# A change to a kernel

A Trainium2 kernel in raw Bass. Each change is traced through the code before it is run; then its result is given, and at the end why.

## The inputs

From the reference program:

~~~python
kernel_name = 'mk_lm_tower_d4_tok_ids256_r4_a9d2ee'
~~~

The reference program's inputs, by name, type and shape:

~~~text
x: int32 [16, 256]
L0_tok_emb: float32 [50257, 64]
L0_tok_W: float32 [64, 64, 9]
L0_tok_b: float32 [64]
L0_attn_Wq: float32 [64, 64]
L0_attn_Wkv: float32 [128, 64]
L0_attn_Wproj: float32 [64, 64]
L0_attn_bproj: float32 [64]
L0_ffn_route_id: int32 [64]
L0_ffn_Wi: float32 [128, 64]
L0_ffn_bi: float32 [128]
L0_ffn_Wr: float32 [2, 16, 128, 128]
L0_ffn_br: float32 [2, 16, 128]
L0_ffn_Ws: float32 [2, 1, 128, 128]
L0_ffn_bs: float32 [2, 1, 128]
L0_ffn_Wo: float32 [64, 128]
L0_ffn_bo: float32 [64]
L1_attn_Wq: float32 [64, 64]
L1_attn_bq: float32 [64]
L1_attn_Wk: float32 [64, 64]
L1_attn_bk: float32 [64]
L1_attn_Wv: float32 [64, 64]
L1_attn_bv: float32 [64]
L1_attn_Wl: float32 [64, 64]
L1_attn_bl: float32 [64]
L1_attn_gamma: float32 [64]
L1_attn_beta: float32 [64]
L1_ffn_gamma: float32 [64]
L1_ffn_beta: float32 [64]
L1_ffn_Wr: float32 [64, 8]
L1_ffn_br: float32 [8]
L1_ffn_W1: float32 [8, 64, 128]
L1_ffn_b1: float32 [8, 128]
L1_ffn_W2: float32 [8, 128, 64]
L1_ffn_b2: float32 [8, 64]
L2_attn_W_Q: float32 [256, 64]
L2_attn_W_K: float32 [64, 64]
L2_attn_W_V: float32 [64, 64]
L2_attn_wq: float32 [4, 64]
L2_attn_wk: float32 [64]
L2_attn_wv: float32 [64]
L2_attn_Wg0: float32 [64, 128]
L2_attn_bg0: float32 [64]
L2_attn_Wg1: float32 [64, 128]
L2_attn_bg1: float32 [64]
L2_attn_Wout: float32 [64, 128]
L2_attn_bout: float32 [64]
L2_ffn_router_w: float32 [8, 64]
L2_ffn_w1: float32 [8, 64, 64]
L2_ffn_b1: float32 [8, 64]
L2_ffn_w2: float32 [8, 64, 64]
L2_ffn_b2: float32 [8, 64]
L3_attn_h0: float32 [64, 64, 1]
L3_attn_numerators: float32 [2, 64, 64, 8]
L3_attn_denumerator: float32 [64, 64, 8]
L3_ffn_attention_mask: float32 [8, 1, 1, 1024]
L3_ffn_wr: float32 [64, 1]
L3_ffn_br: float32 [1]
L3_ffn_w1: float32 [64, 256]
L3_ffn_b1: float32 [256]
L3_ffn_w2: float32 [256, 64]
L3_ffn_b2: float32 [64]
~~~

## The kernel

This version passes the check below. Parts that the changes do not touch are left out, as marked.

~~~python
from contextlib import ExitStack
import concourse.bass as bass
from concourse import mybir
F32 = mybir.dt.float32
BF16 = mybir.dt.bfloat16
I32 = mybir.dt.int32
ALU = mybir.AluOpType
ACT = mybir.ActivationFunctionType
AX = mybir.AxisListType.X
P = 128
B, T, D = 16, 256, 64
CHUNKS = B // 2
U = T // P
G4 = 2 * U
CW = G4 * D
W = 4
ITERS = CHUNKS // W
# ... lines 18 to 23 left out
def bcast(ap, axis, n):
    ap = ap.unsqueeze(axis)
    shape = list(ap.shape)
    shape[axis] = n
    return ap.broadcast_to(shape)
# ... lines 29 to 42 left out
def staircase(engine, stages, depth, then=None):
# ... lines 44 to 57 left out
        nc.tensor.transpose(bank[:, 0:P], C["ident"], C["ident"])
class NormBuffers:
    def __init__(self, nc, ctx, prefix):
        def buf(name, shape):
            return ctx.enter_context(nc.sbuf_tensor(f"{prefix}_{name}", shape, F32))
        n = W * G4
        self.st = buf("halves", [P, n, 6])
        self.gap, self.mean, self.var, self.rstd = (buf(x, [P, n]) for x in ("gap", "mean", "var", "rstd"))
        self.xc, self.xn = buf("xc", [P, W, G4, D]), buf("xn", [P, W, G4, D])
class Norm:
    def __init__(self, nc, prefix, buffers):
        self.S = semaphores(nc, prefix, NORM_SEMAPHORES)
        self.st, self.gap, self.mean, self.var, self.rstd, self.xc, self.xn = (
            buffers.st, buffers.gap, buffers.mean, buffers.var, buffers.rstd, buffers.xc, buffers.xn)
        self.prepared, self.centre_only = False, False
        self.gain, self.eps = 1.0, EPS
def norm_stats(nc, v, S, x_of, N, it):
# ... lines 75 to 80 left out
    nc.vector.tensor_tensor(N.gap[:], mean_e, mean_o, ALU.subtract).then_inc(S["norm_sums"], 1)
    nc.vector.tensor_tensor(N.mean[:], mean_e, mean_o, ALU.add).then_inc(S["norm_sums"], 1)
# ... lines 83 to 85 left out
    nc.vector.tensor_scalar(N.mean[:], N.mean[:], 0.5, None, ALU.mult).then_inc(S["norm_scaled"], 1)
# ... lines 87 to 89 left out
def norm_rstd(nc, pool, S, C, N, it):
    pool.wait_ge(S["norm_var"], it + 1)
    nc.gpsimd.tensor_tensor(N.rstd[:], N.var[:], C.minus_half[:], ALU.pow).then_inc(S["norm_rstd"], 1)
def norm_centre(nc, v, S, x_of, N, xc):
    for w in range(W):
        nc.vector.tensor_tensor(xc[:, w], x_of(w), bcast(N.mean[:, w * G4:(w + 1) * G4], 2, D), ALU.subtract)\
            .then_inc(S["norm_centred"], 1)
def norm_apply(nc, v, S, x_of, N, xc, xn, it):
    norm_centre(nc, v, S, x_of, N, xc)
    for w in range(W):
        v.wait_ge(S["norm_centred"], it * W + w + 1)
# ... lines 101 to 113 stand in the diff
    norm_rstd(nc, pool, C.next_norm.S, C, C.next_norm, 0)
def token_convolution(nc, H, PS, C, dram):
    with ExitStack() as ctx:
        S = semaphores(nc, "tok",
                        "ids windows_read winT_low winT_high winT_ps0 winT_ps1 winT2_low winT2_high "
                        "tailT yT_ps yT y_ps h_new")
        sb = lambda name, shape, dt=F32: ctx.enter_context(nc.sbuf_tensor(name, shape, dt))
        ids = sb("tok_ids", [P, CHUNKS * G4], I32)
# ... lines 122 to 139 left out
        def _(pool):
            pool.wait_ge(S["ids"], 16)
            for it in range(ITERS):
                for w in range(W):
                    if it * W + w >= slots:
                        pool.wait_ge(S["windows_read"], it * W + w - slots + 1)
                    for g in range(G4):
                        at = (it * W + w) * G4 + g
                        nc.gpsimd.indirect_dma_start(
                            win[:, (it * W + w) % slots, g, :], None, dram["emb"],
                            bass.IndirectOffsetOnAxis(ap=ids[:, at:at + 1], axis=0)).then_inc(gathered[it * W + w], 16)
            prepare_next_rstd(nc, pool, C)
        @block.tensor
        def _(pe):
            ident = C["ident"]
            pe.wait_ge(C.sem("base"), C.count("base"))
            for it in range(ITERS):
                for r in range(KC // 2):
                    for w in range(W):
                        if r == 0:
                            pe.wait_ge(gathered[it * W + w], 16 * G4)
# ... lines 161 to 197 left out
        def _(act):
            with act.Fori(0, ITERS) as it:
                for w in range(W):
                    act.wait_ge(S["winT_ps0"], it * W + w + 1)
                    nc.scalar.copy(winT[:, w, 1, :], PS[w][:, 1, :]).then_inc(S["winT_high"], 1)
                for w in range(W):
                    act.wait_ge(S["winT_ps1"], it * W + w + 1)
                    nc.scalar.copy(winT[:, w, 3, :], PS[w][:, 1, :]).then_inc(S["winT2_high"], 1)
                for w in range(W):
                    act.wait_ge(S["windows_read"], it * W + w + 1)
                    nc.scalar.copy(tailT[:, w], PS[w][:, 0, 0:U * P]).then_inc(S["tailT"], 1)
                for w in range(W):
                    act.wait_ge(S["yT_ps"], it * W + w + 1)
                    nc.scalar.copy(yT[:, w, :], PS[w][:, 1, 0:U * P]).then_inc(S["yT"], 1)
# ... lines 212 to 232 left out
def linear_attention(nc, H, PS, C, dram):
    with ExitStack() as ctx:
        S = semaphores(nc, "lin",
                        "ones qk_ps neg expneg qk ctx_ps cm attn_ps den inv aT proj_ps proj h_new xT_ps xT v_ps "
                        "v1")
        sb = lambda name, shape, dt=F32: ctx.enter_context(nc.sbuf_tensor("lin_" + name, shape, dt))
        N, xc, xn = C.norm, C.norm.xc, C.norm.xn
# ... lines 240 to 249 left out
        hx = lambda it: (lambda w: groups(chunk_of(H, it, w)))
# ... lines 251 to 268 left out
        def _(v):
# ... lines 270 to 291 left out
            def invert(it, w):
                v.wait_ge(S["den"], it * W + w + 1)
                nc.vector.reciprocal(inv[:, w], num[:, w]).then_inc(S["inv"], 1)
# ... lines 295 to 335 left out
        def _(pe):
            ident = C["ident"]
# ... lines 338 to 384 left out
SEGS = 2 * T // SEG
RW = 2 * HID + 2
class Experts:
    def __init__(self, nc, ctx, dram):
# ... lines 389 to 394 left out
        self.bias = ctx.enter_context(nc.sbuf_tensor("rff_bias", [P, CHUNKS, 2, SEGS], F32))
# ... lines 396 to 414 left out
def routed_ffn(nc, H, PS, C, dram):
    with ExitStack() as ctx:
        S = semaphores(nc, "rff",
                        "h_new z0_ps z1_ps z0 z1 o_ps xT_ps xT hid_ps h0 h1 h2 oT_ps oT")
        sb = lambda name, shape, dt=F32: ctx.enter_context(nc.sbuf_tensor("rff_" + name, shape, dt))
        N, xc, xn = C.norm, C.norm.xc, C.norm.xn
        S.update(N.S)
        bias = C.experts.bias
# ... lines 423 to 427 left out
        hx = lambda it: (lambda w: groups(chunk_of(H, it, w)))
# ... lines 429 to 473 left out
        def _(act):
            act.wait_ge(C.sem("early"), C.count("early"))
            with act.Fori(0, ITERS) as it:
                for w in range(W):
                    act.wait_ge(S["xT_ps"], it * W + w + 1)
                    nc.scalar.copy(xT[:, w], PS[w][:, 0, 0:U * P]).then_inc(S["xT"], 1)
                for w in range(W):
                    act.wait_ge(S["hid_ps"], (it * W + w) * 2 + 2)
                    nc.scalar.activation(hT[0][:, w].rearrange("p (h n) -> p h n", h=2), PS[w][:, :, 0:T], ACT.Relu,
                                         bias=C["rff_bi"]).then_inc(S["h0"], 1)
                for w in range(W):
                    act.wait_ge(S["z0"], it * W + w + 1)
                    nc.scalar.activation(hT[1][:, w], hT[1][:, w], ACT.Relu).then_inc(S["h1"], 1)
                for w in range(W):
                    act.wait_ge(S["z1"], it * W + w + 1)
                    nc.scalar.activation(hT[2][:, w], hT[2][:, w], ACT.Relu).then_inc(S["h2"], 1)
# ... lines 490 to 494 left out
        def _(pe):
            ident = C["ident"]
            first = C["rff_wi"]
            pe.wait_ge(C.sem("early"), C.count("early"))
            for it in range(ITERS):
                for w in range(W):
                    pe.wait_ge(S["normed"], it * W + w + 1)
# ... lines 502 to 537 left out
def batchnorm_attention(nc, H, PS, C, dram):
    with ExitStack() as ctx:
        S = semaphores(nc, "bna",
                        "zeros h_plus_x bn_var bn_rstd v_ps v score_ps top bound probT_ps probT_low inv out_ps "
                        "scaled attn FT no_sum lower_sum halves aggregated sum1_ps sum1_moved sum2 sum2_ps spread_ps "
                        "bn_mean bn_gap bn_spread bn_gain centred y_ps h_new xT_ps xT qk_ps qk prob probT_high aT_ps aT attnT_ps y")
        sb = lambda name, shape, dt=F32: ctx.enter_context(nc.sbuf_tensor("bna_" + name, shape, dt))
        N, xc, xn = C.norm, C.norm.xc, C.norm.xn
# ... lines 546 to 552 left out
        prob = sb("prob", [P, W, 4, T])
        probT = sb("probT", [P, W, 2, 2 * T])
        aT = sb("aT", [P, W, T])
# ... lines 556 to 562 stand in the diff
        both = sb("both", [P, 2])
        mean, var, gain = sb("bn_mean", [P, 1]), sb("bn_var", [P, 1]), sb("bn_gain", [P, 1])
        gap, shift = sb("bn_gap", [P, 1]), sb("bn_shift", [P, 1])
        block = ctx.enter_context(nc.Block())
        hx = lambda it: (lambda w: groups(chunk_of(H, it, w)))
        TOKENS = B * T
        lower, upper = slice(0, D), slice(D, P)
        y_banks = [PS[0][:, 1, 0:CW], PS[1][:, 0, 0:CW], PS[1][:, 1, 0:CW]]
# ... lines 571 to 575 left out
        def _(pool):
            nc.gpsimd.memset(q[:], 0.0).then_inc(S["zeros"], 1)
            nc.gpsimd.memset(v[:], 0.0).then_inc(S["zeros"], 1)
            def add_x(it):
                for w in range(W):
                    pool.wait_ge(S["normed"], it * W + w + 1)
                    x = hx(it)(w)
                    nc.gpsimd.tensor_tensor(x, x, xn[:, w], ALU.add).then_inc(S["h_plus_x"], 1)
# ... lines 584 to 593 left out
        def _(vec):
            vec.wait_ge(S["zeros"], 2)
            vec.wait_ge(C.sem("early"), C.count("early"))
            def add_bv(it, w):
                vec.wait_ge(S["v_ps"], it * W + w + 1)
                ps = PS[w][:, 1, 0:CW].rearrange("p (u h f) -> p u h f", u=U, h=2)
# ... lines 600 to 614 left out
            def scale_rows(it, w):
                vec.wait_ge(S["inv"], it * W + w + 1)
                vec.wait_ge(S["out_ps"], it * W + w + 1)
                nc.vector.tensor_tensor(scaled[:, w].rearrange("p (u h) f -> p u h f", u=U),
                                        PS[w][:, 1, 0:CW].rearrange("p (u h f) -> p u h f", u=U, h=2),
                                        bcast(inv[:, w].rearrange("p (h u) -> p u h", h=2), 3, D), ALU.mult)\
                    .then_inc(S["scaled"], 1)
            def add_bl(it, w):
                vec.wait_ge(S["scaled"], it * W + w + 1)
                nc.vector.tensor_tensor(attn[:, w], scaled[:, w], bcast(C["bna_bl"], 1, G4), ALU.add)\
                    .then_inc(S["attn"], 1)
            def channel_sums(it, w):
                c, of = it * W + w, FT[:, bass.ds(it * (W * T) + w * T, T)]
                vec.wait_ge(S["FT"], c + 1)
# ... lines 629 to 635 stand in the diff
                      (6, channel_sums)]
            nc.vector.memset(running[:, 0:1], 0.0).then_inc(S["lower_sum"], 1)
            def then(it, ahead, n):
                if ahead and n == 4:
                    norm_stats(nc, vec, S, hx(it + 1), N, it + 1)
                if ahead and n == 5:
                    vec.wait_ge(S["h_plus_x"], it * W + W)
                    norm_apply(nc, vec, S, hx(it + 1), N, xc, xn, it + 1)
            if not N.prepared:
                norm_stats(nc, vec, S, hx(0), N, 0)
                norm_apply(nc, vec, S, hx(0), N, xc, xn, 0)
            staircase(vec, stages, 7, then)
# ... lines 648 to 654 stand in the diff
            vec.wait_ge(S["spread_ps"], 1)
            nc.vector.tensor_scalar(gap[:], PS[0][:, 0, 4:5], 0.5, None, ALU.mult).then_inc(S["bn_gap"], 1)
            nc.vector.tensor_scalar(var[:], PS[0][:, 0, 3:4], 0.5, EPS, ALU.mult, ALU.add).then_inc(S["bn_spread"], 1)
# ... lines 658 to 662 left out
            nc.vector.tensor_scalar(mean[:], PS[0][:, 0, 1:2], 1.0 / TOKENS, None, ALU.mult).then_inc(S["bn_mean"], 1)
            vec.wait_ge(S["bn_mean"], 1)
            nc.vector.tensor_tensor(shift[:], shift[:], mean[:], ALU.subtract).then_inc(S["bn_mean"], 1)
# ... lines 666 to 678 left out
            for c in range(CHUNKS):
                at = slice(c * CW, (c + 1) * CW)
                vec.wait_ge(S["y_ps"], c + 1)
                nc.vector.tensor_tensor(H[:, at], H[:, at], y_banks[c % 3], ALU.add).then_inc(S["h_new"], 1)
# ... lines 683 to 689 left out
        def _(act):
            act.wait_ge(S["zeros"], 2)
            act.wait_ge(C.sem("early"), C.count("early"))
            def copy_xT(it, w):
                act.wait_ge(S["xT_ps"], it * W + w + 1)
                nc.scalar.copy(xT[:, w], PS[w][:, 0, 0:U * P]).then_inc(S["xT"], 1)
            def add_bqk(it, w):
                act.wait_ge(S["qk_ps"], it * W + w + 1)
                for half in range(2):
                    rows = slice(half * D, (half + 1) * D)
                    nc.scalar.activation(q[rows, w, half, :], PS[w][rows, 0, 0:T], ACT.Identity,
                                         bias=C["bna_bq"][rows, :])
# ... lines 702 to 710 left out
            def copy_probT(it, w):
                act.wait_ge(S["probT_ps"], it * W + w + 1)
                nc.scalar.copy(probT[:, w, 1, :], PS[w][:, 1, :]).then_inc(S["probT_high"], 1)
            def copy_aT(it, w):
                act.wait_ge(S["aT_ps"], it * W + w + 1)
                nc.scalar.copy(aT[:, w], PS[w][:, 0, 0:T]).then_inc(S["aT"], 1)
            def copy_FT(it, w):
                act.wait_ge(S["attnT_ps"], it * W + w + 1)
                nc.scalar.copy(FT[:, bass.ds(it * (W * T) + w * T, T)], PS[w][:, 0, 0:T]).then_inc(S["FT"], 1)
            stages = [(6, copy_FT), (4, copy_aT), (3, copy_probT), (2, exponentials), (1, add_bqk), (0, copy_xT)]
# ... lines 721 to 737 stand in the diff
            pe.wait_ge(C.sem("base"), C.count("base"))
            pe.wait_ge(C.sem("early"), C.count("early"))
            def turn_x(it, w):
                pe.wait_ge(S["normed"], it * W + w + 1)
                if later(it):
                    pe.wait_ge(S["FT"], it * W + (w + 1 - W))
                for u in range(U):
                    ins = nc.tensor.transpose(PS[w][:, 0, u * P:(u + 1) * P],
                                              xn[:, w, 2 * u:2 * u + 2, :].rearrange("p g f -> p (g f)"), ident)
# ... lines 747 to 797 left out
            halves = C["bna_halves"].rearrange("p (k n) -> p k n", k=3)
            def spectra(s):
                for k in range(2):
                    C.filter.transform(pe, C, s, k, [PS[2 + k][:, c, :] for c in range(2)])
            pe.wait_ge(S["FT"], CHUNKS)
# ... lines 803 to 807 left out
            nc.tensor.matmul(PS[0][:, 0, 1:2], halves[upper, 1, :], total1[upper, :], start=True, stop=True)\
                .then_inc(S["sum2_ps"], 1)
            pe.wait_ge(S["aggregated"], 1)
            nc.tensor.matmul(PS[0][:, 0, 2:4], halves[:, 0, :], both[:], start=True, stop=True)
            nc.tensor.matmul(PS[0][:, 0, 4:5], halves[:, 2, :], both[:, 0:1], start=True, stop=True)\
                .then_inc(S["spread_ps"], 1)
            spectra(1)
            for c in range(CHUNKS):
                pe.wait_ge(S["y"], c + 1)
                if c >= 3:
# ... lines 818 to 827 stand in the diff
PAIR = 2 * T
NP = CHUNKS // 2
class GateBuffers:
    def __init__(self, sb):
        small, wide = [P, W * G4], [P, W * G4, E8]
# ... lines 833 to 838 left out
        self.nc, self.v, self.S, self.t = nc, v, S, t
# ... lines 840 to 870 left out
        self.stats, self.apply, self.turn, self.copy, self.logits, self.gate, self.parts, self.expand = (
            stats, apply, turn, copy, logits, gate, parts, expand)
# ... lines 873 to 876 left out
def gelu_moe(nc, H, PS, C, dram, pre, hid, again):
# ... lines 878 to 880 left out
    with ExitStack() as ctx:
        S = semaphores(nc, pre,
                       "y_ps h_plus_x h_new gw_read yT b2_split b2 logit_ps exp gate parts parts_zero identb "
                       "gT_ps gT gelu gate_ps gw sel xT_ps xT hid_ps")
        sb = lambda name, shape, dt=F32: ctx.enter_context(nc.sbuf_tensor(f"{pre}_{name}", shape, dt))
        N, xc, xn = C.norm, C.norm.xc, C.norm.xn
# ... lines 887 to 889 left out
        parts = sb("parts", [P, W * 2, D // (U * E8), U * E8], BF16)
# ... lines 891 to 893 left out
        identb = sb("identb", [P, P], BF16)
        b2b, b2r = sb("b2b", [P, PARTS, D], BF16), [sb(f"b2r{k}", [P, D]) for k in range(2)]
        g = sb("g", [P, 2, 2, PAIR])
# ... lines 897 to 903 stand in the diff
        pair_of = lambda ap, pair: ap[:, pair * PAIR:(pair + 1) * PAIR]
        banks = [PS[k // 2][:, k % 2, :] for k in range(2 * W)]
        hid_bank, gate_bank, y_bank, ahead_bank = banks[0:3], banks[3:5], banks[5:7], banks[7]
        ahead_logits = ahead_bank[:, 0:W * G4 * E8]
        lane = lambda half, n=D: slice(half * D, half * D + n)
        steps = [(pair, s) for pair in range(NP) for s in range(SL)]
        n_round = len(steps) // ITERS
        @block.sync
        def _(sp):
            C.load(sp, "win" if again else "rat")
        @block.gpsimd
        def _(pool):
            nc.gpsimd.memset(parts[:], 0.0).then_inc(S["parts_zero"], 1)
            def add_x(it):
                for w in range(W):
# ... lines 919 to 937 stand in the diff
            gating = Gating(nc, v, S, C["prio"], t)
            def gate_logits(it):
                v.wait_ge(S["logit_ps"], it + 1)
                gating.first(it, ahead_logits.rearrange("p (g e) -> p g e", e=E8), bcast(C[pre + "_br"], 1, W * G4))
            def split_gates(it):
                w = t.w[:].rearrange("p (n u) e -> p n (u e)", u=U)
                split(S["parts"], it * 5, w, [parts[:, :, k, :] for k in range(PARTS)], rest)
            def split(ready, n0, src, out, tmp):
                nc.vector.tensor_copy(out[0], src).then_inc(ready, 1)
                v.wait_ge(ready, n0 + 1)
                nc.vector.tensor_tensor(tmp[0][:], src, out[0], ALU.subtract).then_inc(ready, 1)
# ... lines 949 to 951 left out
                nc.vector.tensor_tensor(tmp[1][:], tmp[0][:], out[1], ALU.subtract).then_inc(ready, 1)
                v.wait_ge(ready, n0 + 4)
                nc.vector.tensor_copy(out[2], tmp[1][:]).then_inc(ready, 1)
            def expand(it, k):
                v.wait_ge(S["gT_ps"], it + 1)
                for w in (2 * k, 2 * k + 1):
                    c = it * W + w
                    nc.vector.tensor_tensor(gT[:, c * T:(c + 1) * T].rearrange("p (u q) -> p u q", u=U),
                                            bcast(ahead_bank[:, w * P:(w + 1) * P], 1, U),
                                            bcast(C["gmask"], 2, P), ALU.mult).then_inc(S["gT"], 1)
            def ahead(it, i):
# ... lines 963 to 969 stand in the diff
                    gating.second(it)
                if plan.gate[2] == i:
# ... lines 972 to 976 left out
            def add_output(pair):
                v.wait_ge(S["y_ps"], pair + 1)
                if not again:
                    v.wait_ge(S["h_plus_x"], 2 * pair + 2)
                x = pair_of(H, pair)
# ... lines 982 to 984 left out
            nc.vector.tensor_copy(identb[:], C["ident"]).then_inc(S["identb"], 1)
            v.wait_ge(S["parts_zero"], 1)
# ... lines 987 to 992 stand in the diff
            split_gates(0)
            for k in range(2):
                expand(0, k)
            for i, (pair, s) in enumerate(steps):
                for half in range(2):
# ... lines 998 to 1001 left out
                        v.wait_ge(S["gw_read"], i - 1)
                    nc.vector.tensor_tensor(gw[:, i % 2, half, :], g[:, i % 2, half, :], gate_bank[half], ALU.mult)\
# ... lines 1004 to 1020 stand in the diff
        def _(act):
            b1 = C[pre + "_b1"]
            def copy_x(it, k):
                act.wait_ge(S["xT_ps"], it * 2 + k + 1)
                out = pair_of(xT, it * 2 + k)
                if again:
                    ins = nc.scalar.activation(out, ahead_bank, ACT.Identity, bias=C[pre + "_beta"],
                                               scale=C[pre + "_gamma"])
                else:
                    ins = nc.scalar.copy(out, ahead_bank)
# ... lines 1031 to 1034 left out
            def copy_output(pair):
                act.wait_ge(S["gw_read"], (pair + 1) * SL)
                nc.scalar.copy(yT[:, pair % 2], y_bank[pair % 2]).then_inc(S["yT"], 1)
            act.wait_ge(C.sem(pre), C.count(pre))
# ... lines 1039 to 1051 stand in the diff
                    n = 2 * i + half + 1
                    act.wait_ge(S["hid_ps"], n)
                    if i >= 2:
# ... lines 1055 to 1063 stand in the diff
                if i < n_round:
                    for k in range(2):
                        if plan.copy[k] == i:
# ... lines 1067 to 1071 left out
        def _(pe):
            ident = C["ident"]
# ... lines 1074 to 1077 left out
            def turn_x(it, k):
                for w in (2 * k, 2 * k + 1):
                    pe.wait_ge(S["normed"], it * W + w + 1)
# ... lines 1081 to 1096 left out
            def turn_parts(it):
                pe.wait_ge(S["parts"], it * 5 + 5)
# ... lines 1099 to 1133 left out
            def turn_output(pair):
                pe.wait_ge(S["yT"], pair + 1)
                for k in range(2 * U):
                    ins = nc.tensor.transpose(y_bank[pair % 2][:, k * P:(k + 1) * P], yT[:, pair % 2, k * P:(k + 1) * P],
                                              ident)
                ins.then_inc(S["y_ps"], 1)
            pe.wait_ge(C.sem("base"), C.count("base"))
            pe.wait_ge(C.sem(pre), C.count(pre))
            def spectra(s):
# ... lines 1143 to 1162 stand in the diff
            pe.wait_ge(S["sel"], 1)
            pe.wait_ge(S["b2_split"], 5)
            gates(0)
            for i, (pair, s) in enumerate(steps):
                if i == n_round - 1:
# ... lines 1168 to 1206 left out
def window_attention(nc, H, PS, C, dram):
    with ExitStack() as ctx:
        S = semaphores(nc, "win",
                        "zeros kv_ms kv_rms ms rms roped v pv_ps0 pv_ps1 tables masks mixed_ps mixed squares kv_sums square_sums kv_rmsed rmsed "
                        "rope_terms qT_ps qT score_ps top shifted prob probT_ps probT inv O0 O1 "
                        "back_terms0 back_terms1 turned0 turned1 OT_ps OT y_ps biased h_new xT_ps xT kv_ps kv q_ps kT_ps kT")
        sb = lambda name, shape, dt=F32: ctx.enter_context(nc.sbuf_tensor("win_" + name, shape, dt))
        N, xc, xn = C.norm, C.norm.xc, C.norm.xn
# ... lines 1215 to 1244 left out
        x_of = lambda c: groups(H[:, c * CW:(c + 1) * CW])
# ... lines 1246 to 1304 left out
        def _(vec):
# ... lines 1306 to 1315 left out
            nc.vector.tensor_copy(identb[:], C["ident"]).then_inc(S["masks"], 1)
# ... lines 1317 to 1337 left out
            def scale_kv(c):
                vec.wait_ge(S["kv_rms"], c + 1)
                x = qkv[:, c % W, QG:].rearrange("p g h f -> p h g f")
                nc.vector.tensor_tensor(x, x, bcast(of_kv(rms[:, c % W]), 3, D), ALU.mult).then_inc(S["kv_rmsed"], 1)
            def scale_q(c):
                w = c % W
                vec.wait_ge(S["rms"], c + 1)
                nc.vector.tensor_tensor(qkv[:, w, 0:QG].rearrange("p g h f -> p h g f"),
                                        PS[w][:].rearrange("p h (g f) -> p h g f", f=D),
                                        bcast(of_q(rms[:, w]), 3, D), ALU.mult).then_inc(S["rmsed"], 1)
            def rotate(c):
# ... lines 1349 to 1352 left out
                nc.vector.tensor_tensor(a, x, bcast(cosw[:], 1, 2), ALU.mult).then_inc(S["rope_terms"], 1)
# ... lines 1354 to 1359 left out
            def row_tops(c):
# ... lines 1361 to 1366 left out
                nc.vector.tensor_tensor(e[:, c % 2].rearrange("p (h b) k -> p h b k", h=2), s, bcast(t, 3, SPAN),
                                        ALU.subtract).then_inc(S["shifted"], 1)
            def scale_rows(c, half):
# ... lines 1370 to 1375 left out
                nc.vector.tensor_tensor(O[:, c % 2, :, half].rearrange("p (i g) f -> p i g f", i=2), o[:, :, :, 0:D],
                                        bcast(r, 3, D), ALU.mult).then_inc(S["O0"] if half == 0 else S["O1"], 1)
# ... lines 1378 to 1383 left out
            def normalise(c):
# ... lines 1385 to 1389 left out
                nc.vector.tensor_tensor(xc[:, w], x_of(c), bcast(N.mean[:, at], 2, D), ALU.subtract)\
                    .then_inc(S["norm_centred"], 1)
                vec.wait_ge(S["norm_centred"], c + 1)
                vec.wait_ge(S["norm_rstd"], 2)
                nc.vector.tensor_tensor(xn[:, w], xc[:, w], bcast(N.rstd[:, at], 2, D), ALU.mult)\
                    .then_inc(S["normed"], 1)
            def then(n):
                if n == 62:
                    norm_stats(nc, vec, S, lambda w: x_of(W + w), N, 1)
                if n == 588:
                    vec.wait_ge(S["h_new"], W)
                    vec.wait_ge(S["xT_ps"], CHUNKS)
# ... lines 1402 to 1407 stand in the diff
            vec.wait_ge(S["h_new"], CHUNKS)
        @block.scalar
        def _(act):
            act.wait_ge(C.sem("win"), C.count("win"))
            act.wait_ge(S["zeros"], 5)
            def copy_xT(c):
                act.wait_ge(S["xT_ps"], c + 1)
                nc.scalar.copy(xT[:, c % W], PS[c % W][:, 0, 0:T]).then_inc(S["xT"], 1)
# ... lines 1416 to 1426 left out
            def copy_kT(c):
                act.wait_ge(S["kT_ps"], c + 1)
                nc.scalar.copy(kT[:, c % W, WIN:], PS[c % W][:, 0, 0:T]).then_inc(S["kT"], 1)
            def copy_qT(c):
                act.wait_ge(S["qT_ps"], c + 1)
                act.wait_ge(S["tables"], 3)
                for j in range(HEADS):
                    ins = nc.scalar.activation(
                        qT[:, c % 2, :, j, :].rearrange("p (u b) q -> p u b q", u=U),
                        PS[c % W][:, :, j * P:(j + 1) * P].rearrange("p u (b q) -> p u b q", q=BLK), ACT.Copy,
                        scale=wqk[:, j:j + 1])
# ... lines 1438 to 1454 left out
        def _(pe):
            ident = C["ident"]
            wq, wkv = C["win_qkv"][:, 0:HEADS * D], C["win_qkv"][:, HEADS * D:]
            pe.wait_ge(C.sem("win"), C.count("win"))
            def turn_x(c):
                w = c % W
                pe.wait_ge(S["normed"], c + 1)
# ... lines 1462 to 1489 left out
            def halves(ap):
# ... lines 1491 to 1583 left out
def gelu_moe_64(nc, H, PS, C, dram):
    gelu_moe(nc, H, PS, C, dram, "m2", 64, False)
ORDER = 8
TAPS = ORDER + 1
LT = T // 2
PAIRS = D // 2
# ... lines 1590 to 1595 stand in the diff
        self.ht = ctx.enter_context(nc.sbuf_tensor("rat_ht", [P, 2, D * D], F32))
        self.inv = work.enter_context(nc.sbuf_tensor("rat_inv", [P, STEPS, STEP], F32))
        self.taps = self.inv[:].rearrange("p s n -> p (s n)")
        self.raw = {}
# ... lines 1600 to 1602 left out
        self.made, self.moved = ([sem(f"{x}{k}") for k in range(2)] for x in ("made", "moved"))
    def hold(self, ctx, steps):
        raw = ctx.enter_context(self.nc.sbuf_tensor(f"rat_raw{steps[0]}", [P, len(steps), 2, 2, STEP], F32))
        for k, s in enumerate(steps):
            self.raw[s] = raw[:, k]
    def load(self, sp):
        sp.dma_start(self.taps, self.dram["rat_taps"]).then_inc(self.loaded, 16)
    def of(self, s):
        return self.ht[:, :, s * STEP:(s + 1) * STEP]
    def transform(self, pe, C, s, k, to):
# ... lines 1613 to 1615 left out
        if s:
            pe.wait_ge(self.moved[k], s)
        for c in range(2):
# ... lines 1619 to 1630 stand in the diff
        self.nc.scalar.activation(self.of(s), self.raw[s][:, 1], ACT.Square).then_inc(self.squared, 1)
    def ratio(self, pool, s, scratch):
        pool.wait_ge(self.moved[0], s + 1)
        pool.wait_ge(self.squared, s + 1)
        of = self.of(s)
        self.nc.gpsimd.tensor_tensor(self.inv[:, s], of[:, 0], of[:, 1], ALU.add).then_inc(self.power, 1)
        num, den = self.raw[s][:, 0], self.raw[s][:, 1]
        if s:
            pool.wait_ge(self.sums, 2 * s)
        self.nc.gpsimd.tensor_tensor(scratch, bcast(num[:, 1], 1, 2), den, ALU.mult).then_inc(self.terms, 1)
        pool.wait_ge(self.terms, 2 * s + 1)
        self.nc.gpsimd.tensor_tensor(den, bcast(num[:, 0], 1, 2), den, ALU.mult).then_inc(self.terms, 1)
        pool.wait_ge(self.power, s + 1)
        pool.wait_ge(self.terms, 2 * s + 2)
        self.nc.gpsimd.tensor_tensor(of[:, 0], den[:, 0], scratch[:, 1], ALU.add).then_inc(self.sums, 1)
        self.nc.gpsimd.tensor_tensor(of[:, 1], scratch[:, 0], den[:, 1], ALU.subtract).then_inc(self.sums, 1)
    def invert(self, v, n):
        s, k = n // 4, n % 4
        at = self.inv[:, s, k * P:(k + 1) * P]
        v.wait_ge(self.power, s + 1)
        self.nc.vector.reciprocal(at, at).then_inc(self.inverted, 1)
    def scale(self, pool, s):
        pool.wait_ge(self.inverted, 4 * s + 4)
        pool.wait_ge(self.sums, 2 * s + 2)
        self.nc.gpsimd.tensor_tensor(self.of(s), self.of(s), bcast(self.inv[:, s], 1, 2), ALU.mult).then_inc(self.ready, 1)
def rational_convolution(nc, H, PS, C, dram):
    with ExitStack() as ctx:
        S = semaphores(nc, "rat",
                        "zeros xf_ps xf_act xf_dve nyq nyq_done hf_ps bias hf_re hf_im ends prod_ps prod_even "
                        "prod_odd prodT_ps x1 Y out_ps h_new")
        sb = lambda name, shape, dt=F32: ctx.enter_context(nc.sbuf_tensor("rat_" + name, shape, dt))
        N, xc, xn = C.norm, C.norm.xc, C.norm.xn
# ... lines 1663 to 1674 left out
        bias = sb("bias", [P, PAIRS])
        banks = [PS[k // 2][:, k % 2, :] for k in range(2 * W)]
        block = ctx.enter_context(nc.Block())
        x_of = lambda c: groups(H[:, c * CW:(c + 1) * CW])
# ... lines 1679 to 1701 left out
        def _(v):
            v.wait_ge(C.sem("rat"), C.count("rat"))
            if not N.prepared:
                norm_stats(nc, v, S, x_of, N, 0)
# ... lines 1706 to 1719 stand in the diff
            norm_stats(nc, v, S, lambda w: x_of(W + w), N, 1)
            move_xf(1)
            for c in (W, W + 1):
# ... lines 1723 to 1726 left out
            signs = bcast(C["rat_signs"], 1, PAIRS)
# ... lines 1728 to 1744 left out
            for g in range(PAIRS // 2):
# ... lines 1746 to 1750 left out
                nc.vector.tensor_tensor(bias[:, two], im[:, :, 1, 0], level[:, two], ALU.add).then_inc(S["bias"], 1)
# ... lines 1752 to 1759 left out
            with v.Fori(0, LT // 8 // 8) as it:
                for r in range(4):
                    v.wait_ge(S["prod_ps"], it * 8 + 2 * r + 1)
                    nc.vector.tensor_copy(prod[:, :, bass.ds(it * 64 + 16 * r, 8)],
                                          banks[2 * r].rearrange("p (l n) -> p n l", l=8)).then_inc(S["prod_even"], 1)
# ... lines 1765 to 1781 left out
        def _(act):
            act.wait_ge(C.sem("rat"), C.count("rat"))
            def move_xf(c):
                act.wait_ge(S["xf_ps"], c + 1)
                copy_xf(nc.scalar.copy, c).then_inc(S["xf_act"], 1)
            def real_parts(g):
# ... lines 1788 to 1792 left out
                act.wait_ge(S["bias"], g + 1)
# ... lines 1794 to 1803 left out
            with act.Fori(0, LT // 8 // 8) as it:
                for r in range(4):
                    act.wait_ge(S["prod_ps"], it * 8 + 2 * r + 2)
                    nc.scalar.copy(prod[:, :, bass.ds(it * 64 + 16 * r + 8, 8)],
                                   banks[2 * r + 1].rearrange("p (l n) -> p n l", l=8)).then_inc(S["prod_odd"], 1)
# ... lines 1809 to 1816 left out
        def _(pe):
            ident = C["ident"]
# ... lines 1819 to 1900 left out
def depth_ffn(nc, H, PS, C, dram):
    with ExitStack() as ctx:
        S = semaphores(nc, "dep",
                        "stored h_plus_x wb own wn compared rank taken scale y_ps ys h_new xT_ps xT wb_ps hid0_ps "
                        "hid1_ps hid0 hid1 yT_ps yT")
        sb = lambda name, shape, dt=F32: ctx.enter_context(nc.sbuf_tensor("dep_" + name, shape, dt))
        N, xc, xn = C.norm, C.norm.xc, C.norm.xn
# ... lines 1908 to 1912 left out
        junk = sb("junk", [P, 2, 2, T])
        larger, equal = sb("larger", [P, W, 2 * U]), sb("equal", [P, W, 2 * U])
        scale = sb("scale", [P, W, 2 * U])
# ... lines 1916 to 1919 left out
        hx = lambda it: (lambda w: groups(chunk_of(H, it, w)))
# ... lines 1921 to 1932 left out
        def _(pool):
            def add_x(it):
                for w in range(W):
                    pool.wait_ge(S["normed"], it * W + w + 1)
                    x = hx(it)(w)
                    nc.gpsimd.tensor_tensor(x, x, xn[:, w], ALU.add).then_inc(S["h_plus_x"], 1)
# ... lines 1939 to 1952 left out
                    nc.vector.tensor_tensor(own[:, w], wb[:, w], bcast(C["ident"], 1, 2 * U), ALU.mult)\
# ... lines 1954 to 1977 left out
                nc.vector.tensor_tensor(scale[:], scale[:], wn[:], ALU.mult).then_inc(S["scale"], 1)
# ... lines 1979 to 2000 left out
        def _(act):
            act.wait_ge(C.sem("dep"), C.count("dep"))
            with act.Fori(0, ITERS) as it:
# ... lines 2004 to 2006 left out
                for w in range(W):
                    act.wait_ge(S["wb_ps"], it * W + w + 1)
                    nc.scalar.activation(wb[:, w].rearrange("p k q -> p (k q)"), PS[w][:, 1, :], ACT.Identity,
                                         bias=C["dep_br"]).then_inc(S["wb"], 1)
                for w in range(W):
                    for s in range(SLABS):
                        act.wait_ge(S["hid0_ps"] if s == 0 else S["hid1_ps"], it * W + w + 1)
                        nc.scalar.activation(hid[:, w, s, :], PS[w][:, s, :], ACT.Gelu_apprx_tanh,
                                             bias=C["dep_b1"][:, s:s + 1]).then_inc(S["hid0"] if s == 0 else S["hid1"], 1)
# ... lines 2016 to 2020 left out
        def _(pe):
            ident = C["ident"]
# ... lines 2023 to 2069 left out
def lay_out(np, x):
# ... lines 2071 to 2104 left out
    lower, upper = np.kron([[1], [0]], np.tile(eye, 2)), np.kron([[0], [1]], np.tile(eye, 2))
# ... lines 2106 to 2212 left out
        at, where = 0, {}
# ... lines 2214 to 2259 left out
def tower(nc, dram, layout, out):
    with ExitStack() as ctx:
        H = ctx.enter_context(nc.sbuf_tensor("H", [P, CHUNKS * CW], F32))
        PS = [ctx.enter_context(nc.psum_tensor(f"PS{w}", [P, 2, 512], F32)) for w in range(W)]
        C = Packed(nc, ctx, layout, dram)
        minus_half = ctx.enter_context(nc.sbuf_tensor("minus_half", [P, W * G4], F32))
        C.minus_half = minus_half
        const = ctx.enter_context(nc.semaphore("const"))
        C.out = out
# ... lines 2269 to 2288 left out
        twice = norms[stages.index(gelu_moe_128)]
        twice.gain, twice.eps = 1.0 + EPS, EPS * EPS
        for stage in stages:
            if stage is batchnorm_attention:
                filter_ctx = ctx.enter_context(ExitStack())
# ... lines 2294 to 2300 stand in the diff
            C.norm = norms[stages.index(stage)]
            C.next_norm = norms[(stages.index(stage) + 1) % len(stages)]
            with nc.cleanup_on_exit():
                stage(nc, H, PS, C, dram)
            if stage is routed_ffn:
                experts_ctx.close()
            if stage is gelu_moe_128:
                raw_ctx.close()
# ... lines 2309 to 2325 left out
~~~

## The check

Each version is built for the chip and then run in the instruction-level simulator with its race detector on. The run must end, and the outputs must be finite and agree with the reference within bounds. A version can fail by a data race, a semaphore race, a deadlock, NaN or inf, wrong values, a read of memory that it has not written, or a refusal by the build. The simulator fills memory that was never written with NaN and refuses most reads of bytes that still belong to an earlier tile.

## Change 1, to the kernel above

~~~diff
--- before.py
+++ after.py
@@ -101,13 +101,23 @@
         v.wait_ge(S["norm_rstd"], it + 1)
         nc.vector.tensor_tensor(xn[:, w], xc[:, w], bcast(N.rstd[:, w * G4:(w + 1) * G4], 2, D), ALU.mult)\
             .then_inc(S["normed"], 1)
-def prepare_next(nc, v, H, C, stats, apply):
+def norm_apply_fused(nc, v, S, x_of, N, xn, it):
+    v.wait_ge(S["norm_rstd"], it + 1)
+    for w in range(W):
+        for g in range(G4):
+            at = slice(w * G4 + g, w * G4 + g + 1)
+            ins = nc.vector.tensor_scalar(xn[:, w, g], x_of(w)[:, g, :], N.mean[:, at], N.rstd[:, at],
+                                          ALU.subtract, ALU.mult)
+        ins.then_inc(S["normed"], 1)
+def prepare_next(nc, v, H, C, stats, apply, fused=False):
     N, x_of = C.next_norm, lambda w: groups(chunk_of(H, 0, w))
     N.prepared = True
     if stats:
         norm_stats(nc, v, N.S, x_of, N, 0)
     if apply and N.centre_only:
         norm_centre(nc, v, N.S, x_of, N, N.xc)
+    elif apply and fused:
+        norm_apply_fused(nc, v, N.S, x_of, N, N.xn, 0)
     elif apply:
         norm_apply(nc, v, N.S, x_of, N, N.xc, N.xn, 0)
 def prepare_next_rstd(nc, pool, C):
@@ -556,7 +566,7 @@
         scaled = sb("scaled", [P, W, G4, D])
         attn = sb("attn", [P, W, G4, D])
         FT = sb("FT", [P, CHUNKS * T])
-        junk = sb("junk", [P, CHUNKS * T])
+        junk = sb("junk", [D, T])
         running = sb("running", [D, CHUNKS + 1])
         total1, total2 = sb("total1", [P, 1]), sb("total2", [P, 1])
         halves_of = sb("halves_of", [P, CHUNKS, 6])
@@ -629,7 +639,7 @@
                 nc.vector.bn_stats(halves_of[:, bass.ds(c, 1), :].rearrange("p o k -> p (o k)"), of)\
                     .then_inc(S["halves"], 1)
                 vec.wait_ge(S["lower_sum"], c + 1)
-                nc.vector.tensor_scalar(junk[lower, bass.ds(it * (W * T) + w * T, T)], of[lower, :], 0.0,
+                nc.vector.tensor_scalar(junk[:], of[lower, :], 0.0,
                                         running[:, bass.ds(c, 1)], ALU.add, ALU.add,
                                         accum_out=running[:, bass.ds(c + 1, 1)]).then_inc(S["lower_sum"], 1)
             stages = [(5, scale_rows), (5, add_bl), (3, copy_probT), (2, row_tops), (2, bounds), (1, add_bv),
@@ -648,7 +658,8 @@
             vec.wait_ge(S["sum1_ps"], 1)
             nc.vector.tensor_copy(total2[:], PS[0][:, 0, 0:1]).then_inc(S["sum1_moved"], 1)
             vec.wait_ge(S["sum1_moved"], 1)
-            nc.vector.tensor_scalar(junk[upper, :], FT[upper, :], 0.0, total2[upper, :], ALU.add, ALU.add,
+            vec.wait_ge(S["halves"], CHUNKS)
+            nc.vector.tensor_scalar(FT[upper, :], FT[upper, :], 0.0, total2[upper, :], ALU.add, ALU.add,
                                     accum_out=total1[upper, :]).then_inc(S["sum2"], 1)
             vec.wait_ge(S["halves"], CHUNKS)
             nc.vector.bn_aggr(both[:], halves_of[:]).then_inc(S["aggregated"], 1)
@@ -721,17 +732,18 @@
             staircase(act, stages, 7)
             def move_spectra(s):
                 for k in range(2):
-                    C.filter.move(act, s, k, [PS[2 + k][:]])
+                    C.filter.move(act, nc.scalar.copy, s, k, [PS[2 + k][:]])
             move_spectra(0)
             move_spectra(1)
             for c in range(CHUNKS):
                 at = slice(c * T, (c + 1) * T)
                 act.wait_ge(S["centred"], c + 1)
-                nc.scalar.activation(junk[:, at], FT[:, at], ACT.Relu, bias=C["bna_beta"]).then_inc(S["y"], 1)
+                nc.scalar.activation(FT[:, at], FT[:, at], ACT.Relu, bias=C["bna_beta"]).then_inc(S["y"], 1)
             C.filter.square(act, 0)
             move_spectra(2)
             C.filter.square(act, 1)
             move_spectra(3)
+            move_spectra(4)
         @block.tensor
         def _(pe):
             ident = C["ident"]
@@ -818,10 +830,10 @@
                     pe.wait_ge(S["h_new"], c - 2)
                 for u in range(U):
                     at = c * T + u * P
-                    ins = nc.tensor.transpose(y_banks[c % 3][:, u * P:(u + 1) * P], junk[:, at:at + P], ident)
+                    ins = nc.tensor.transpose(y_banks[c % 3][:, u * P:(u + 1) * P], FT[:, at:at + P], ident)
                 ins.then_inc(S["y_ps"], 1)
-            spectra(2)
-            spectra(3)
+            for s in range(2, EARLY_STEPS):
+                spectra(s)
 E8 = 8
 PARTS = 3
 PW = PARTS * U * E8
@@ -897,7 +909,7 @@
         gw = sb("gw", [P, 2, 2, PAIR])
         yT = sb("yT", [P, 2, PAIR])
         if again:
-            C.filter.hold(ctx, range(STEPS // 2, STEPS))
+            C.filter.hold(ctx, range(EARLY_STEPS, STEPS))
             scratch = sb("scratch", [P, 2, STEP])
         block = ctx.enter_context(nc.Block())
         hx = lambda it: (lambda w: groups(chunk_of(H, it, w)))
@@ -919,19 +931,29 @@
                     pool.wait_ge(S["normed"], it * W + w + 1)
                     x = hx(it)(w)
                     nc.gpsimd.tensor_tensor(x, x, xn[:, w], ALU.add).then_inc(S["h_plus_x"], 1)
-            for it in range(ITERS):
-                if it or not N.prepared:
-                    norm_rstd(nc, pool, S, C, N, it)
-                if not again:
-                    add_x(it)
-                    for s in range(STEPS // 2, 3 * STEPS // 4) if it else range(STEPS // 2):
-                        C.filter.scale(pool, s)
-                else:
-                    for s in range(3, STEPS) if it else range(3):
-                        C.filter.ratio(pool, s, scratch[:])
-            prepare_next_rstd(nc, pool, C)
-            if not again:
-                for s in range(3 * STEPS // 4, STEPS):
+            if not N.prepared:
+                norm_rstd(nc, pool, S, C, N, 0)
+            if again:
+                C.filter.ratio(pool, 0, scratch[:])
+                pool.wait_ge(S["parts"], 5)
+                C.filter.ratio(pool, 1, scratch[:])
+                norm_rstd(nc, pool, S, C, N, 1)
+                C.filter.ratio(pool, 2, scratch[:])
+                pool.wait_ge(S["parts"], 10)
+                for s in range(3, 6):
+                    C.filter.ratio(pool, s, scratch[:])
+                prepare_next_rstd(nc, pool, C)
+                for s in range(6, STEPS):
+                    C.filter.ratio(pool, s, scratch[:])
+            else:
+                add_x(0)
+                norm_rstd(nc, pool, S, C, N, 1)
+                add_x(1)
+                pool.wait_ge(S["parts"], 10)
+                for s in range(4):
+                    C.filter.scale(pool, s)
+                prepare_next_rstd(nc, pool, C)
+                for s in range(4, STEPS):
                     C.filter.scale(pool, s)
         @block.vector
         def _(v):
@@ -963,7 +985,7 @@
                 if plan.stats == i:
                     norm_stats(nc, v, S, hx(it), N, it)
                 if plan.apply == i:
-                    norm_apply(nc, v, S, hx(it), N, xc, xn, it)
+                    norm_apply_fused(nc, v, S, hx(it), N, xn, it)
                 if plan.gate[0] == i:
                     gate_logits(it)
                 if plan.gate[1] == i:
@@ -987,6 +1009,9 @@
             if not N.prepared:
                 norm_stats(nc, v, S, hx(0), N, 0)
                 norm_apply(nc, v, S, hx(0), N, xc, xn, 0)
+            if again:
+                for k in range(2):
+                    C.filter.move(v, nc.vector.tensor_copy, EARLY_STEPS, k, [banks[3 + 2 * k + c] for c in range(2)])
             gate_logits(0)
             gating.second(0)
             gating.weights(0)
@@ -1004,17 +1029,17 @@
                         .then_inc(S["gw"], 1)
                 if s == 2 and pair >= 1:
                     add_output(pair - 1)
-                if not again:
-                    C.filter.invert(v, 2 * STEPS + i)
-                elif i >= n_round:
+                if again and i >= n_round:
                     C.filter.invert(v, i - n_round)
+                elif not again and i in LATE_PIECES:
+                    C.filter.invert(v, 3 * STEPS + LATE_PIECES.index(i))
                 if i < n_round:
                     ahead(1, i)
                 elif i == n_round + plan.stats + SL // 2:
                     v.wait_ge(S["h_new"], 2)
                     prepare_next(nc, v, H, C, True, False)
                 elif i == n_round + plan.apply + SL // 2:
-                    prepare_next(nc, v, H, C, False, True)
+                    prepare_next(nc, v, H, C, False, True, True)
             add_output(NP - 1)
             v.wait_ge(S["h_new"], NP)
         @block.scalar
@@ -1039,13 +1064,12 @@
             nc.scalar.copy(sel[:], C[pre + "_sel"]).then_inc(S["sel"], 1)
             def move_spectra(s):
                 for k in range(2):
-                    C.filter.move(act, s, k, [banks[3 + 2 * k + c] for c in range(2)])
-            if again:
-                move_spectra(4)
+                    C.filter.move(act, nc.scalar.copy, s, k, [banks[3 + 2 * k + c] for c in range(2)])
             for k in range(2):
                 copy_x(0, k)
             if again:
-                move_spectra(5)
+                move_spectra(6)
+                move_spectra(7)
             exponentials(0)
             for i, (pair, s) in enumerate(steps):
                 for half in range(2):
@@ -1055,9 +1079,7 @@
                         act.wait_ge(S["gw"], n - 4)
                     nc.scalar.activation(g[:, i % 2, half, :], hid_bank[(n - 1) % 3], ACT.Gelu, bias=b1[:, s:s + 1])\
                         .then_inc(S["gelu"], 1)
-                if again and i < 2:
-                    move_spectra(6 + i)
-                elif again and 2 <= i < 8:
+                if again and 2 <= i < 8:
                     C.filter.square(act, i)
                 if s == 1 and pair >= 1:
                     copy_output(pair - 1)
@@ -1143,20 +1165,19 @@
                 for k in range(2):
                     C.filter.transform(pe, C, s, k, [banks[3 + 2 * k + c] for c in range(2)])
             if again:
-                spectra(4)
+                spectra(5)
             for k in range(2):
                 turn_x(0, k)
             if again:
-                spectra(5)
+                spectra(6)
             logits(0)
+            if again:
+                spectra(7)
             hidden(0)
             hidden(1)
-            if again:
-                spectra(6)
             pe.wait_ge(S["identb"], 1)
             turn_parts(0)
             if again:
-                spectra(7)
                 for k in range(2):
                     pe.wait_ge(C.filter.moved[k], STEPS)
             pe.wait_ge(S["gT"], W)
@@ -1402,6 +1423,8 @@
                     prepare_next(nc, vec, H, C, True, False)
                 if n == 634:
                     prepare_next(nc, vec, H, C, False, True)
+                if 580 <= n < 644 and n % 8 == 4:
+                    C.filter.invert(vec, 2 * STEPS + (n - 580) // 8)
             ladder([(0, normalise), (88, sum_kv_squares), (93, sum_q_squares), (109, scale_kv), (122, scale_q),
                     (136, rotate), (185, row_tops), (218, lambda c: scale_rows(c, 0)),
                     (231, lambda c: scale_rows(c, 1)), (281, add_output)], 57, then)
@@ -1590,6 +1613,8 @@
 STEP = 512
 QUAD = 32
 STEPS = D * D // STEP
+EARLY_STEPS = 5
+LATE_PIECES = (2, 3, 4, 8, 9, 10, 11, 12)
 class Filter:
     def __init__(self, nc, ctx, work, dram):
         self.nc, self.dram = nc, dram
@@ -1619,12 +1644,14 @@
             rows = slice((2 * k + c) * QUAD, (2 * k + c + 1) * QUAD)
             self.nc.tensor.matmul(to[c], C["rat_spectrum"][rows, :], self.taps[rows, s * STEP:(s + 1) * STEP],
                                   start=True, stop=True).then_inc(self.made[k], 1)
-    def move(self, act, s, k, parts):
-        act.wait_ge(self.made[k], 2 * s + 2)
+    def move(self, engine, copy, s, k, parts):
+        engine.wait_ge(self.made[k], 2 * s + 2)
+        if s:
+            engine.wait_ge(self.moved[k], s)
         raw = self.raw[s][:, k]
         n = 2 // len(parts)
         for j, ps in enumerate(parts):
-            ins = self.nc.scalar.copy(raw[:, j * n:(j + 1) * n], ps)
+            ins = copy(raw[:, j * n:(j + 1) * n], ps)
         ins.then_inc(self.moved[k], 1)
     def square(self, act, s):
         act.wait_ge(self.moved[1], s + 1)
@@ -1706,14 +1733,13 @@
                 norm_apply(nc, v, S, x_of, N, xc, xn, 0)
             def normalise(c):
                 w = c - W
-                at = slice(w * G4, (w + 1) * G4)
                 v.wait_ge(S["xf_ps"], w + 1)
-                nc.vector.tensor_tensor(xc[:, w], x_of(c), bcast(N.mean[:, at], 2, D), ALU.subtract)\
-                    .then_inc(S["norm_centred"], 1)
-                v.wait_ge(S["norm_centred"], c + 1)
                 v.wait_ge(S["norm_rstd"], 2)
-                nc.vector.tensor_tensor(xn[:, w], xc[:, w], bcast(N.rstd[:, at], 2, D), ALU.mult)\
-                    .then_inc(S["normed"], 1)
+                for g in range(G4):
+                    of = slice(w * G4 + g, w * G4 + g + 1)
+                    ins = nc.vector.tensor_scalar(xn[:, w, g], x_of(c)[:, g, :], N.mean[:, of], N.rstd[:, of],
+                                                  ALU.subtract, ALU.mult)
+                ins.then_inc(S["normed"], 1)
             def move_xf(c):
                 v.wait_ge(S["xf_ps"], c + 1)
                 copy_xf(nc.vector.tensor_copy, c).then_inc(S["xf_dve"], 1)
@@ -2294,7 +2320,7 @@
                 work_ctx = ctx.enter_context(ExitStack())
                 C.filter = Filter(nc, filter_ctx, work_ctx, dram)
                 raw_ctx = ctx.enter_context(ExitStack())
-                C.filter.hold(raw_ctx, range(0, STEPS // 2))
+                C.filter.hold(raw_ctx, range(0, EARLY_STEPS))
             if stage is token_convolution:
                 experts_ctx = ctx.enter_context(ExitStack())
                 C.experts = Experts(nc, experts_ctx, dram)
~~~

### Trace

1. Hunks, in order.
   - Norm helpers: new `norm_apply_fused`, and `prepare_next` gains `fused`. Touches xn, N.mean, N.rstd, `norm_rstd`, `normed`; it has no `norm_centred`.
   - Batchnorm: `junk` shrinks to [D, T]; the upper sum, the Relu and the transposes now use FT.
   - Batchnorm spectra: `move` takes a copy function; step 4 is added on PE and ACT (PS[2], PS[3], raw[4]).
   - gelu_moe: raw held for steps 5 to 7; the pool order is rewritten; round 1 uses the fused apply; step 5 is moved by Vector.
   - gelu_moe: invert pieces rescheduled; `prepare_next(..., False, True, True)`; ACT moves 6 and 7; PE spectra at new places.
   - Window: eight `invert` calls in `then`.
   - Filter: EARLY_STEPS = 5, LATE_PIECES, and `move` waits on `moved`.
   - Rational: `normalise` fused, without `norm_centred`.
   - Tower: raw hold of 5 steps.

2. Batchnorm storage. `junk` goes from 8*256*4 = 8192 bytes to 1024 bytes per partition. Raw goes from 4 to 5 steps of 2*2*512*4 = 8192 bytes. Net growth is 1024 bytes. In the 128 stage raw is 40 + 24 KiB against 32 + 32 KiB, which is equal. The full total cannot be formed from the printed lines.

3. `junk[:]` is rewritten at each c. Trip c waits `lower_sum >= c + 1`, and the previous write is what raised it (for c = 0 the memset did). At c = 7 it waits for 8. The WAW is ordered. The shape [64, 256] equals `of[lower, :]`.

4. Does the in-place upper sum destroy data that `bn_stats` still reads? The added `vec.wait_ge(S["halves"], CHUNKS)` comes first, so all eight reads are complete. Later, `shift` depends on `mean`, which reads the result of `sum2_ps`. The centring lines are left out. The stored element is presumably x + 0.0, with the second add being the accumulation: the lower chain `running[c]` to `running[c+1]` needs that meaning. The in-place Relu waits `centred >= c + 1`, and the transpose waits `y >= c + 1`. This holds on the printed lines.

5. Spectra hand-off. Batchnorm moves steps 0 to 4, so moved[k] = 5. In the 128 stage PE `spectra(5)` waits moved[k] >= 5 and passes, raising made[k] to 12. Vector `move(5)` waits 12 and then moved >= 5, giving 6. PE `turn_x` uses banks[7]; ACT copies it. `spectra(6)` waits 6, ACT `move(6)` waits made 14, giving 7. `logits(0)` comes next, then `spectra(7)` waits 7, and ACT moves it to 8 ahead of `exponentials(0)`. Banks 3 to 6 go to gates and outputs only after `pe.wait_ge(C.filter.moved[k], STEPS)`. The two engines that increment `moved` are ordered by the added `engine.wait_ge(self.moved[k], s)`. No cycle and no semaphore race.

6. Taps and inv share bytes. `ratio(s)` writes inv[:, s] after moved[0] >= s+1 and squared >= s+1; `square(s)` waited moved[1] >= s+1. Every tap read of step s is therefore over. Closed.

7. Pool order in the 128 stage: ratio 0; parts 5 (`split_gates(0)` gives five); ratio 1; rstd 1; ratio 2 needs squared 3, from ACT at i = 2; parts 10; ratios 3 to 5; next rstd; ratios 6 and 7. Squares reach 8 at i = 7. The old code's pieces, 2*STEPS plus one per 64-stage step, imply 16 steps there and 32 in the 128 stage, so n_round = 16. Vector inverts 0 to 15 at i = 16 to 31; piece 12 needs power 4, which does not depend on Vector's second round. No cycle.

8. Invert coverage. Window: n = 580, 588, ..., 636 gives 16 to 23. The 64 stage: 3*8 + 0..7 gives 24 to 31, the last at i = 12. All 32 pieces are present and in order, so `scale(7)` waiting for `inverted >= 32` is met.

9. Fused apply in round 1. `tensor_scalar` takes two [P, 1] fp32 scalars of equal dtype, as the Trainium skill's VectorE page demands for two pointer scalars. In the 64 stage the pool issues `add_x(0)` before `norm_rstd` 1. Each Q7 core, by the GPSIMD page, starts the next instruction after its own share, and an instruction completes when all eight are done, so xn is free once `norm_rstd` is 2.

10. Who else counts on `norm_centred`? The unfused apply raises it through `norm_centre`, four times per round. `norm_apply_fused` raises only `normed`. For a norm prepared by the fused path, `norm_centred` enters the next stage at 0 where it was 4.

11. Which stages receive such a norm? Both gelu_moe stages call `prepare_next(nc, v, H, C, False, True, True)` on `C.next_norm`. Rational was adapted: its `normalise` no longer mentions `norm_centred`. The 128 stage loads "win" (`C.load(sp, "win" if again else "rat")`), and window's inverts need the powers made in the 128 stage, so window is indicated as its successor. The stage list itself is left out.

12. Window's `normalise` is not in the diff. It still reads: subtract with `.then_inc(S["norm_centred"], 1)`, then `vec.wait_ge(S["norm_centred"], c + 1)`, then `vec.wait_ge(S["norm_rstd"], 2)`. Needing rstd 2 makes it the second round, c = 4 to 7; round 1 statistics come at n == 62. Before the change: 4 from preparation, the c = 4 subtract makes 5, and the wait for 5 passes. After it: 0 from preparation, the c = 4 subtract makes 1, and the wait is for 5. Vector is in order and the later subtracts stand behind this wait, so nothing raises the count.

13. Could `centre_only` save it? That branch precedes the fused one and raises the count four times. It would leave `normed` at 0, while window's PE `turn_x(0)` waits `normed >= 1`. The printed `normalise` cannot supply that for c < 4, since it waits for rstd 2. Five lines of `normalise` are left out, so this is strongly indicated rather than proved.

14. In window, PE `turn_x(4)` waits `normed >= 5` and Vector stands at `norm_centred >= 5`. The block never ends. The stages before it close on the printed lines, and no data race appears earlier. The forecast is a hang in window attention on every schedule; the remaining doubt is the unseen stage order and `centre_only`.

Verdict before the run: it deadlocks (chance of passing: 17 in 100).

### Result

The version deadlocked.

~~~text
DeadlockException: Deadlock detected!
simulate(): machine quiescent with 50 timeline(s) still parked — deadlock:
  core 0 I-4494: parked on SemWait { wait: SyncWait { sync_type: semaphore, id: 208, ant_name: Some("win_v"), wait_mode: sem_ge_imm, wait_value: Some(3), wait_reg: None }, receive_overhead_ns: 0 }
  core 0 I-4545: parked on SemWait { wait: SyncWait { sync_type: semaphore, id: 231, ant_name: Some("win_O1"), wait_mode: sem_ge_imm, wait_value: Some(1), wait_reg: None }, receive_overhead_ns: 35 }
  core 0 I-4789: parked on SemWait { wait: SyncWait { sync_type: semaphore, id: 150, ant_name: Some("norm5_norm_centred"), wait_mode: sem_ge_imm, wait_value: Some(5), wait_reg: None }, receive_overhead_ns: 11 }
  core 0 I-5136: parked on SemWait { wait: SyncWait { sync_type: semaphore, id: 225, ant_name: Some("win_shifted"), wait_mode: sem_ge_imm, wait_value: Some(2), wait_reg: None }, receive_overhead_ns: 8 }
[cut]
~~~

## Trying a fix

Step 12 already found this fault. `norm5_norm_centred` is parked on 5, which is `c + 1` for c = 4, with one increment available under the fused preparation. The parks on `win_v` 3, `win_O1` 1 and `win_shifted` 2 are likely downstream; the message is cut.

~~~diff
--- before.py
+++ after.py
@@ -1411,5 +1411,5 @@
                 nc.vector.tensor_tensor(xc[:, w], x_of(c), bcast(N.mean[:, at], 2, D), ALU.subtract)\
                     .then_inc(S["norm_centred"], 1)
-                vec.wait_ge(S["norm_centred"], c + 1)
+                vec.wait_ge(S["norm_centred"], c - W + 1)
                 vec.wait_ge(S["norm_rstd"], 2)
                 nc.vector.tensor_tensor(xn[:, w], xc[:, w], bcast(N.rstd[:, at], 2, D), ALU.mult)\
~~~

The subtracts for c = 4 to 7 raise `norm_centred` to 1 to 4, and the patched waits ask for exactly 1 to 4, so each multiply follows its own subtract. No storage changes. The count assumes that preparation adds nothing, likely with `centre_only` unset. Rational already dropped this semaphore. The main risk is a later fault that the hang hid, in the moved `invert` and `scale` calls or the fused rational `normalise`. Chance of passing: 75 in 100.

The patched version passed the check.

The pass confirms that the stale count was the only fault the check could find; the patched version was not run on a chip. The patch cures the hang and keeps every fused apply. It ties window's wait to a preparation that leaves `norm_centred` at 0: after an unfused one the wait would pass early. Fusing window's `normalise`, as rational's is, would avoid that.

## Why change 1 failed

An absolute semaphore wait, on a semaphore that nothing clears or lowers, compares with the count since the semaphore's start. Its value must include the increments, also those of an earlier stage, that come before the one it waits for, and it must not ask for increments that nothing supplies while the wait stands. The rule follows from `then_inc` and `wait_ge` alone. Before the change, `norm_centre`, called by `norm_apply` in `prepare_next`, supplied one increment for each of the W chunks, which `c + 1` took for granted. A chip would hang as well, since the count comes from the program's own increments (not run).

The trace in hindsight. The forecast of the trace was right. Steps 10 and 12 decided it. Step 9 holds: the printed lines show no direct wait of the fused writes on `h_plus_x`, but each Q7 core finishes its share of `add_x(0)` before it starts on `norm_rstd`, and `norm_rstd` completes only when all eight cores are done. Its increment to 2 therefore comes after every read of xn by `add_x(0)`. The patched version keeps that order. Steps 2, 4, 11 and 13 lean on left-out lines. The failing run settles the doubt about stage order and `centre_only`.

To carry over. When a helper that is shared through a hand-over between stages is replaced by a fused one, list every semaphore the old one raised and recount each absolute wait in the next stage that continues its count.
